# A change to a kernel

A Trainium2 kernel in raw Bass. Each change is traced through the code before it is run; then its result is given, and at the end why.

## The inputs

From the reference program:

~~~python
kernel_name = 'mk_adaln_attn_ffn_d2_seqx_r8_dee0a3'
~~~

The reference program's inputs, by name, type and shape:

~~~text
x: float32 [32, 32, 512]
cond_512: float32 [32, 64]
L0_cond_weights: float32 [4, 32, 32, 3]
L0_cond_biases: float32 [4, 32]
L0_cond_mod_w: float32 [4, 32, 64]
L0_cond_mod_b: float32 [4, 32]
L0_attn_Wqkv: float32 [6144, 512]
L0_attn_Wo: float32 [512, 4096]
L0_cond2_weights: float32 [4, 32, 32, 3]
L0_cond2_biases: float32 [4, 32]
L0_cond2_mod_w: float32 [4, 32, 64]
L0_cond2_mod_b: float32 [4, 32]
L0_ffn_weight: float32 [512, 512]
L0_ffn_lora_A: float32 [8, 512, 16]
L0_ffn_lora_B: float32 [8, 16, 512]
L0_ffn_gw1: float32 [32, 512]
L0_ffn_gb1: float32 [32]
L0_ffn_ln_gamma: float32 [32]
L0_ffn_ln_beta: float32 [32]
L0_ffn_gw2: float32 [8, 32]
L0_ffn_gb2: float32 [8]
L1_cond_weights: float32 [4, 32, 32, 3]
L1_cond_biases: float32 [4, 32]
L1_cond_mod_w: float32 [4, 32, 64]
L1_cond_mod_b: float32 [4, 32]
L1_attn_wq_a: float32 [128, 512]
L1_attn_q_a_ln_w: float32 [128]
L1_attn_wq_b: float32 [4096, 128]
L1_attn_wkv_a: float32 [96, 512]
L1_attn_kv_a_ln_w: float32 [32]
L1_attn_wkv_b: float32 [6144, 32]
L1_attn_wo: float32 [512, 4096]
L1_cond2_weights: float32 [4, 32, 32, 3]
L1_cond2_biases: float32 [4, 32]
L1_cond2_mod_w: float32 [4, 32, 64]
L1_cond2_mod_b: float32 [4, 32]
L1_ffn_W_base: float32 [512, 512]
L1_ffn_b_base: float32 [512]
L1_ffn_W_router: float32 [8, 512]
L1_ffn_A: float32 [8, 16, 512]
L1_ffn_B: float32 [8, 512, 16]
~~~

## The kernel

This version passes the check below. Parts that the changes do not touch are left out, as marked.

~~~python
import math
from contextlib import ExitStack
import numpy as np
# ... lines 4 to 9 stand in the diff
B, C, L = 32, 32, 512
P = 128
R = P // C
T = L // R
G = 4
NGROUP = B // G
TOK = B * C
NTILE = TOK // P
HALF = 512
NHALF = TOK // HALF
NET, LAYER, TAPS = 4, 4, 3
# ... lines 21 to 23 left out
HD, NH, NKV = 128, 32, 8
GQ = NH // NKV
# ... lines 26 to 43 left out
FFN_BANK = (4, 5, 6, 7, 0, 1, 2, 3)
# ... lines 45 to 69 left out
    return np.repeat(np.eye(R, dtype=np.float32), C, 0)
# ... lines 71 to 73 left out
NE, RANK, TOPK = 8, 16, 2
NGATE = 32
# ... lines 76 to 106 left out
        self.eng, self.sem, self.n = eng, sem, 0
# ... lines 108 to 112 left out
    def link(self, ins):
        self.mark(ins)
        self.wait()
# ... lines 116 to 123 stand in the diff
        stream = sb("stream", [P, B, T])
        xt = sb("xt", [P, R, TOK])
        wblk = sb("wblk", [P, NET, NBLKS, C])
        ident = sb("ident", [P, P])
# ... lines 128 to 131 left out
        cbias = sb("cbias", [P, NET, LAYER])
        NACT = 2 * G * (T + 2)
        acts = sb("acts", [P, 6 * NACT])
        act0, act1 = (acts[:, n * NACT:(n + 1) * NACT].rearrange("p (a g t) -> p a g t", a=2, g=G) for n in range(2))
# ... lines 136 to 147 stand in the diff
                self.at = 0
            def take(self, *shape, parts=P):
                n = int(np.prod(shape))
                v = arena[0:parts, self.at:self.at + n]
                self.at += n
                assert self.at <= ARENA, self.at
                if len(shape) == 1:
# ... lines 155 to 167 stand in the diff
        f1_in = sp0.take(R, NAT1)
        f1_out = sp0.take(R, P)
        f1_bias = sp0.take(1, R)
        sp1 = Spare()
        sp1.at = sp0.at
# ... lines 173 to 177 left out
        sp2.at = sp0.at
        late = sp2.take(4, TOK)
        sp3 = Spare()
        sp3.at = sp0.at
# ... lines 182 to 188 stand in the diff
        conv = Region()
        act4 = conv.take(2, G, T)
        setup = Region()
        setup.at = 2048
        wrep = setup.take(NET * LAYER, TAPS, C)
        factor = setup.take(TAPS, NBLKS)
        tmpw = setup.take(2, 12 * C)
# ... lines 196 to 203 left out
        dval = setup.take(NET * LAYER, B)
        att0 = Region()
        rot = att0.take(2, 2, HALF)
        qk = att0.take(1 + GQ, TOK)
# ... lines 208 to 214 stand in the diff
        nat = ffn.take(NTILE, NAT0)
        gate_a = ffn.take(NTILE, NGATE)
        gate_b = ffn.take(NTILE, NGATE)
        gate_p = ffn.take(NTILE, NE, NGATE)
# ... lines 219 to 234 left out
        rms = att1.take(4, NTILE)
        probs1 = att1.take(2, 16, C)
# ... lines 237 to 242 stand in the diff
        wo1 = att1b.take(2, GQ, R * P)
        probs1_t = fresh[:, :, :, :].rearrange("p b r c -> p (b r c)").rearrange(
            "p (a g j q) -> p a g j q", a=NTILE, g=GQ, j=G)
        made = fresh[:, :, :, :].rearrange("p b r c -> p (b r c)")
# ... lines 247 to 253 left out
        s_stream = [sem(f"stream_pair{i}_loaded") for i in range(NGROUP // 2)]
        s_const = sem("constants_made")
# ... lines 256 to 260 left out
        s_wblk = [sem(f"net{n}_conv_blocks_ready") for n in range(NET)]
# ... lines 262 to 267 left out
        s_turn = sem("conv_output_turned")
        s_xt = [sem(f"tokens_ready{p}") for p in range(2)]
# ... lines 270 to 278 stand in the diff
        s_score = sem("l0_scores_done")
        s_pull = sem("scores_turned")
# ... lines 281 to 283 left out
        s_exp = sem("exponentials_ready")
        s_recip = sem("row_sums_inverted")
# ... lines 286 to 292 stand in the diff
        s_nat = [sem(f"ffn{n}_token_products_done") for n in range(2)]
        s_natc = [sem(f"ffn{n}_token_products_copied") for n in range(2)]
# ... lines 295 to 306 left out
        s1_wo = [sem(f"l1_wo{p}_loaded") for p in range(2)]
# ... lines 308 to 330 left out
        s_back = [sem(f"stage{n}_turned_back") for n in range(4)]
        s_added = [sem(f"stage{n}_stream_updated") for n in range(4)]
        nets = [int(s[1]) for s in stages if s[0] == "c"]
        SOFT0 = 2 * NKV if "a0" in stages else 0
        def done(net, per):
            return nets.index(net) * per
# ... lines 337 to 344 stand in the diff
            for layer in range(LAYER):
                n, b = NBLK[layer], BLK0[layer]
                acc = wblk[:, net, b:b + n, :]
                t = tmp[:, 0:n * C].rearrange("p (n c) -> p n c", c=C)
                for k in range(TAPS):
                    w = wrep[:, net * LAYER + layer, k, :].unsqueeze(1).broadcast_to([P, n, C])
                    f = factor[:, k, b:b + n].unsqueeze(2).broadcast_to([P, n, C])
                    ch.link(eng.tensor_tensor(acc if k == 0 else t, w, f, ALU.mult))
                    if k:
                        last = eng.tensor_tensor(acc, acc, t, ALU.add)
                        if k < TAPS - 1:
                            ch.link(last)
                if layer < LAYER - 1:
                    ch.link(last)
            last.then_inc(s_wblk[net], 1)
        @block.sync
        def _(sp):
# ... lines 362 to 370 left out
            for i in range(NGROUP // 2):
                pair = slice(2 * i * G, 2 * (i + 1) * G)
                sp.dma_start(stream[:, pair, :], a["x"][:, pair, :]).then_inc(s_stream[i], 16)
            sp.dma_start(rope0[:, :, :], a["rope0"]).then_inc(s_const_loaded, 16)
# ... lines 375 to 392 stand in the diff
                sp.dma_start(f0_out, a["f0_out"]).then_inc(s_fw[0], 16)
                sp.dma_start(f0_rows[:, 0, :], a["f0_rows"]).then_inc(s_fw[0], 16)
            if "f1" in stages:
                sp.dma_start(f1_in, a["f1_in"]).then_inc(s_fw[1], 16)
                sp.dma_start(f1_out, a["f1_out"]).then_inc(s_fw[1], 16)
# ... lines 398 to 404 stand in the diff
                    sp.wait_ge(s_fdve[0], 4)
                sp.dma_start(a1_in, a["a1_in"]).then_inc(s1_w, 16)
# ... lines 407 to 412 left out
                if "f0" in stages:
                    sp.wait_ge(s_back[1], NGROUP)
# ... lines 415 to 420 left out
            if dump == "final":
                for i in range(NGROUP // 2):
                    pair = slice(2 * i * G, 2 * (i + 1) * G)
                    sp.wait_ge(s_added[3], 2 * i + 2)
                    sp.dma_start(out[:, pair, :], stream[:, pair, :]).then_inc(s_out, 16)
                sp.wait_ge(s_out, 16 * (NGROUP // 2))
            if dump == "stream":
                sp.wait_ge(s_added[nets[-1]], NGROUP)
                sp.dma_start(out, stream[:, :, :].rearrange("p b t -> p (b t)")).then_inc(s_out, 16)
                sp.wait_ge(s_out, 16)
            if dump == "xt":
                for p in range(2):
                    sp.wait_ge(s_xt[p], done(nets[-1], 4) + NGROUP // 2)
                sp.dma_start(out, xt[:, :, :].rearrange("p r n -> p (r n)")).then_inc(s_out, 16)
# ... lines 435 to 437 left out
        def _(pe):
# ... lines 439 to 446 left out
            def blk(net, layer, first, count=4):
                b = BLK0[layer] + first
# ... lines 449 to 456 stand in the diff
                    pe.wait_ge(s_in, done(net, 8) + g + 1)
                    x = act0[:, p]
# ... lines 459 to 463 left out
                for i in range(NGROUP // 2):
                    for p in range(2):
                        g = 2 * i + p
                        pe.wait_ge((s_eva, s_evd)[p][0], done(net, 4) + i + 1)
# ... lines 468 to 475 left out
                    for p in range(2):
                        g = 2 * i + p
                        pe.wait_ge(s_evd[1], done(net, 8) + g + 1)
# ... lines 479 to 487 left out
                    for p in range(2):
                        g = 2 * i + p
                        pe.wait_ge(s_eva[2], done(net, 8) + g + 1)
                        pe.wait_ge(s_evd[2], done(net, 8) + g + 1)
# ... lines 492 to 498 left out
                    for p in range(2):
                        g = 2 * i + p
                        pe.wait_ge((s_eva, s_evd)[p][3], done(net, 4) + i + 1)
                        if i:
                            pe.wait_ge(s_xt[p], done(net, 4) + i)
                        for j in range(G):
                            last = pe.transpose(ps[:, TURN[p], j * P:(j + 1) * P], act4[:, p, j, :], ident[:, :])
                        last.then_inc(s_turn, 1)
# ... lines 507 to 534 stand in the diff
                        if i:
                            pe.wait_ge(s_pull, 2 * (i - 1) + t + 1)
                        for m in range(4):
                            for j in range(G):
                                b = (4 * t + m) * G + j
                                last = pe.matmul(ps[32 * j:32 * j + 32, 3 + t, m * P:(m + 1) * P],
# ... lines 541 to 581 stand in the diff
                for p in range(2):
                    pe.wait_ge(s_xt[p], done(2 * n + 1, 4) + NGROUP // 2)
                pe.wait_ge(s_fw[n], 64)
# ... lines 585 to 591 left out
                def main(k):
                    half, r_out = k // 4, k % 4
# ... lines 594 to 596 left out
                def lora(k):
                    half, r_out = k // 4, k % 4
# ... lines 599 to 621 left out
            def attention1():
                for p in range(2):
                    pe.wait_ge(s_xt[p], done(2, 4) + NGROUP // 2)
                pe.wait_ge(s1_w, 80)
                pe.wait_ge(s1_wm, 48)
                def project(m):
                    o = ps[:, m // 2, (m % 2) * 256:(m % 2) * 256 + QA + QK1]
                    for r in range(R):
                        last = pe.matmul(o, xt[:, r, m * P:(m + 1) * P], a1_in[:, r, :],
                                         start=(r == 0), stop=(r == R - 1))
                    if m % 2:
                        last.then_inc(s1_nat, 1)
# ... lines 634 to 664 left out
                def queries(i, tiles):
                    for k in tiles:
                        if k >= 4 or i:
                            pe.wait_ge(s1_rot, 8 * i + k - 3)
                        g, half = k // 2, k % 2
# ... lines 670 to 683 left out
                def pv(i):
                    for half in range(2):
                        pe.wait_ge(s1_place, 2 * i + half + 1)
                        if i:
                            pe.wait_ge(s1_head, 2 * i + half - 1)
                        for m in range(4):
                            q = 4 * half + m
                            for g in range(GQ):
                                last = pe.matmul(ps[32 * g:32 * g + 32, 5 + half, m * P:(m + 1) * P],
                                                 values1[:, q, :], probs1_t[:, q, g, :, :].rearrange("k j q -> k (j q)"),
                                                 start=True, stop=True)
                        last.then_inc(s1_pv, 1)
# ... lines 696 to 713 left out
                for n in range(8):
                    half, r_out = n // 4, n % 4
# ... lines 716 to 719 left out
            def turn_back(stage, ready):
                for what, count in ready:
                    pe.wait_ge(what, count)
                for g in range(NGROUP):
# ... lines 724 to 728 left out
                    last.then_inc(s_back[stage], 1)
# ... lines 730 to 745 left out
        def _(act):
# ... lines 747 to 749 left out
            act.wait_ge(s_const, 2)
            act.activation(dval[:, :, :], ps[:, 1, :].rearrange("p (n b) -> p n b", b=B), ACT.Sqrt,
                           bias=eps[:, 0:1], scale=CONV_SCALE ** 2).then_inc(s_sqrt, 1)
            def conv_stack(net):
                if net == nets[0]:
                    act.wait_ge(s_scales, 1)
                for i in range(NGROUP // 2):
                    for layer, p in CONV_STEPS:
# ... lines 758 to 762 left out
                        dst = [act1[:, p], act2[:, p, 0], act3[:, p, 0], act4[:, p]][layer]
                        off = 0 if layer == 3 else 1
                        act.wait_ge(s_conv[layer], done(net, 16) + 2 * g + 1 if wide else done(net, 8) + g + 1)
                        for j in range(G):
                            b = g * G + j
                            bias = cbias[:, net, 3:4] if layer == 3 else mid_bias[:, net, layer, b:b + 1]
                            last = act.activation(dst[:, j, off:off + T], bank[:, j * T:(j + 1) * T],
                                                  ACT.Identity, bias=bias, scale=mid_scale[:, net, layer, b:b + 1])
# ... lines 771 to 800 stand in the diff
                    act.wait_ge(s_nat[n], q + 1)
                    act.activation(nat[:, 2 * q:2 * q + 2, 0:width],
                                   ps[:, q, :].rearrange("p (a b) -> p a b", a=2)[:, :, 0:width],
                                   ACT.Copy).then_inc(s_natc[n], 1)
# ... lines 805 to 816 left out
                for k in range(0, 8, 2):
                    half, r_out = k // 4, k % 4
# ... lines 819 to 823 left out
            def attention1():
                def copy_projection(q):
                    act.wait_ge(s1_nat, q + 1)
                    act.activation(nat1[:, 2 * q:2 * q + 2, :],
                                   ps[:, q, :].rearrange("p (a b) -> p a b", a=2)[:, :, 0:QA + QK1],
                                   ACT.Copy).then_inc(s1_natc, 1)
                def copy_query_weights(q):
                    act.wait_ge(s1_wq, q + 1)
                    act.activation(wq1[:, 16 * q:16 * q + 16, ROT:QK1],
                                   ps[:, 4 + q, :].rearrange("p (h l) -> p h l", l=LAT), ACT.Copy).then_inc(s1_wqc, 1)
# ... lines 834 to 875 left out
                for k in range(0, 8, 2):
                    half, r_out = k // 4, k % 4
# ... lines 878 to 893 left out
        def _(dve):
# ... lines 895 to 899 left out
            def zero_pads():
                rows_of = acts[:, :].rearrange("p (n t) -> p n t", t=T + 2)
                dve.memset(rows_of[:, :, 0:1], 0.0)
                dve.memset(rows_of[:, :, T + 1:T + 2], 0.0).then_inc(s_const, 1)
# ... lines 904 to 923 left out
            for k in range(3):
                src = s4 if k == 1 else d4
# ... lines 926 to 932 left out
            def conv_stack(net):
                for i in range(NGROUP // 2):
                    for layer, p in CONV_STEPS:
# ... lines 936 to 940 left out
                        dst = [act1[:, p], act2[:, p, 1], act3[:, p, 1], act4[:, p]][layer]
                        off = 0 if layer == 3 else 1
                        dve.wait_ge(s_conv[layer], done(net, 16) + 2 * g + 2 if wide else done(net, 8) + g + 1)
# ... lines 944 to 948 left out
                        if layer == 1:
# ... lines 950 to 953 left out
                            dve.wait_ge(s_eva[layer], done(net, 8) + g + 1)
                            end = act2[0:32, p, 0, :, 1]
                            last = dve.tensor_tensor(end, end, edge[0:32, net, samples], ALU.add)
# ... lines 957 to 963 stand in the diff
                    dve.transpose(probs[:, t, :, :].rearrange("p a b -> p (a b)"), ps[:, 3 + t, :])\
# ... lines 965 to 984 left out
            def attention0():
# ... lines 986 to 992 stand in the diff
                    x = ps[:, k % 3, :].rearrange("p (b s) -> p b s", s=C)
                    y = rot[:, k % 2, :, :].rearrange("p a (b s) -> p a b s", s=C)
                    dve.tensor_tensor(y[:, 0], x, cos.unsqueeze(1).broadcast_to([P, HALF // C, C]), ALU.mult)
                    for h in range(2):
                        src, dst = slice(64 * h, 64 * h + 64), slice(64 - 64 * h, 128 - 64 * h)
# ... lines 998 to 1005 stand in the diff
                        if i + 1 < NKV:
# ... lines 1007 to 1009 left out
                        if k == 3:
# ... lines 1011 to 1022 stand in the diff
                    x = stream[:, g * G:(g + 1) * G, :]
                    dve.tensor_tensor(x, ps[:, TURN[g % 2], :].rearrange("p (b t) -> p b t", t=T), x, ALU.add)\
                        .then_inc(s_added[stage], 1)
            def over(x, shape):
                return x.unsqueeze(len(shape) - 1).broadcast_to(shape)
            def choose(v, first, second, m1, m2, key, top):
                shape = [P, NTILE, NE]
# ... lines 1030 to 1038 left out
            def gate0():
                row = lambda k, n: f0_rows[:, 0, k:k + n]
                tiles = [P, NTILE, NGATE]
                shape = [P, NTILE, NE]
                per_tile = lambda x: x.unsqueeze(1).broadcast_to([P, NTILE, x.shape[-1]])
                dve.wait_ge(s_fw[0], 64)
# ... lines 1045 to 1050 left out
                dve.tensor_reduce(col[:, 1, :], gate_b, AX.X, ALU.add).then_inc(s_gate[0], 1)
# ... lines 1052 to 1086 left out
            def gate1():
                shape = [P, NTILE, NE]
# ... lines 1089 to 1104 left out
            def ffn(n):
                (gate0, gate1)[n]()
                for k in range(1, 8, 2):
                    half, r_out = k // 4, k % 4
                    dve.wait_ge(s_ffn[n], k + 1)
                    dst = fresh[:, half * 16:half * 16 + 16, r_out, :]
                    src = ps[:, FFN_BANK[k], :].rearrange("p (b c) -> p b c", c=C)
# ... lines 1112 to 1116 left out
            def attention1():
# ... lines 1118 to 1141 left out
                def rotate(i, k):
# ... lines 1143 to 1150 left out
                    for h in range(2):
                        src, dst = slice(32 * h, 32 * h + 32), slice(32 - 32 * h, 64 - 32 * h)
# ... lines 1153 to 1179 left out
                for k in range(1, 8, 2):
                    half, r_out = k // 4, k % 4
# ... lines 1182 to 1184 left out
            for st in stages:
                if st[0] == "c":
# ... lines 1187 to 1194 stand in the diff
                    add_back(1)
                if st == "a1":
# ... lines 1197 to 1205 left out
        def _(pool):
# ... lines 1207 to 1209 left out
            def conv_stack(net):
                for g in range(NGROUP):
# ... lines 1212 to 1215 left out
                    if g >= 2:
                        pool.wait_ge(s_conv[0], done(net, 8) + g - 1)
# ... lines 1218 to 1226 stand in the diff
                    pool.tensor_tensor(probs[:, t], probs[:, t], causal[:, :].unsqueeze(1)
                                       .broadcast_to([P, 16, C]), ALU.add).then_inc(s_masked, 1)
            def soft_shift(i, n0, probs, stat):
                for t in range(2):
                    pool.wait_ge(s_max, n0 + 2 * i + t + 1)
                    pool.tensor_tensor(probs[:, t], probs[:, t], stat[:, t, 0, :].unsqueeze(2)
                                       .broadcast_to([P, 16, C]), ALU.subtract).then_inc(s_shift, 1)
# ... lines 1234 to 1238 left out
            def attention1():
# ... lines 1240 to 1243 left out
                def rope_add(i, k):
# ... lines 1245 to 1248 left out
                    pool.tensor_tensor(q1[i % 2][0:QK1, k // 2, (k % 2) * HALF:(k % 2 + 1) * HALF],
                                       rot1[0:QK1, k % 2, 0, :], rot1[0:QK1, k % 2, 1, :],
                                       ALU.add).then_inc(s1_rope, 1)
# ... lines 1252 to 1262 left out
            def attention0():
                def rope_add(i, k):
                    n = 10 * i + k
                    pool.wait_ge(s_rot, n + 1)
                    if i and k == 0:
# ... lines 1268 to 1275 stand in the diff
                        if i + 1 < NKV:
                            rope_add(i + 1, k)
                        if k == 1:
# ... lines 1279 to 1291 stand in the diff
def lay_out(inp):
    a = {}
    a["x"] = inp["x"].reshape(B, C, T, R).transpose(3, 1, 0, 2).reshape(P, B, T)
    a["style"] = inp["cond_512"].T
    nets = ["L0_cond", "L0_cond2", "L1_cond", "L1_cond2"]
# ... lines 1297 to 1308 left out
    a["wrep"] = contracted.reshape(C, n, TAPS, C)
    qkv = inp["L0_attn_Wqkv"].reshape((NH + 2 * NKV) * HD, T, R)
# ... lines 1311 to 1317 stand in the diff
    def out_of(x):
        return x.reshape(T, R, x.shape[1]).transpose(2, 1, 0)
# ... lines 1320 to 1365 left out
~~~

## The check

Each version is built for the chip and then run in the instruction-level simulator with its race detector on. The run must end, and the outputs must be finite and agree with the reference within bounds. A version can fail by a data race, a semaphore race, a deadlock, NaN or inf, wrong values, a read of memory that it has not written, or a refusal by the build. The simulator fills memory that was never written with NaN and refuses most reads of bytes that still belong to an earlier tile. The race detector takes semaphore waits and drains, with what follows from them, as order. Queue order serves between TensorE's matmuls and transposes, except in the row-tile case below; on another engine it does not order a compute instruction's write after an earlier compute instruction's read, whatever the distance. It also counts as data races, when nothing orders them, two engines on one PSUM bank and 32-partition quadrant, reads included; two matmuls from different row tiles of one tiling mode into one bank and quadrant; and two Pool instructions in which different Q7 cores both read or both write the same 16 partitions, the cores being counted from each operand's start partition. A wait on an engine's compute instruction covers its earlier compute instructions. Most reads of SBUF or PSUM bytes last written under another tensor's name are refused, padding included.

## Change 1, to the kernel above

~~~diff
--- before.py
+++ after.py
@@ -4,6 +4,7 @@
 import concourse.bass as bass
 from concourse import mybir
 F32 = mybir.dt.float32
+F32R = mybir.dt.float32r
 ACT = mybir.ActivationFunctionType
 ALU = mybir.AluOpType
 AX = mybir.AxisListType
@@ -116,8 +117,14 @@
 def build(nc, a, out, stages=("c0", "a0", "c1", "f0", "c2", "a1", "c3", "f1"), dump="final"):
     ctx = ExitStack()
     with ctx:
+        place = {}
         def sb(name, shape):
-            return ctx.enter_context(nc.sbuf_tensor(name, shape, F32))
+            at = place[name] = -(-nc.sbuf_base // 32) * 32
+            t = ctx.enter_context(nc.sbuf_tensor(name, shape, F32))
+            assert nc.sbuf_base == at + 4 * int(np.prod(shape[1:]))
+            return t
+        def rounded(name, shape, where, skip=0):
+            return nc.alloc_sbuf_tensor_at(name, shape, F32R, offset=place[where] + 4 * skip)
         def sem(name):
             return ctx.enter_context(nc.semaphore(name))
         ps = ctx.enter_context(nc.psum_tensor("ps", [P, 8, 512], F32))
@@ -136,12 +143,18 @@
         act2, act3 = (acts[:, n * NACT:(n + 2) * NACT].rearrange("p (a h g t) -> p a h g t", a=2, h=2, g=G)
                       for n in (2, 4))
         fresh = sb("fresh", [P, B, R, C])
-        w_qkv = sb("w_qkv", [P, 2, R, 6 * HD])
-        w_o = sb("w_o", [P, GQ, R, P])
+        WPART = 7 * HD
+        w_l0 = sb("w_l0", [P, 2 * R * WPART + GQ * R * P])
+        w_hi = rounded("w_hi", [P, R, WPART], "w_l0")
+        w_lo = rounded("w_lo", [P, R, WPART], "w_l0", R * WPART)
+        wo_lo = rounded("wo_lo", [P, GQ, R, P], "w_l0", 2 * R * WPART)
+        wo_hi = rounded("wo_hi", [P, GQ, R, P], "acts", R * WPART)
+        xt_hi = rounded("xt_hi", [P, R, TOK], "xt")
+        xt_lo = rounded("xt_lo", [P, NGROUP, R, P], "stream")
         rope0 = sb("rope0", [P, 2, C])
         causal = sb("causal", [P, C])
         eps = sb("eps", [P, 1])
-        ARENA = 18560
+        ARENA = 18496
         arena = sb("arena", [P, ARENA])
         class Region:
             def __init__(self):
@@ -155,13 +168,14 @@
                     return v
                 names = "abcd"[:len(shape)]
                 return v.rearrange(f"p ({' '.join(names)}) -> p {' '.join(names)}", **dict(zip(names, shape)))
-        spare = w_qkv[:, :, :, :].rearrange("p a r n -> p (a r n)")
+        NSPARE = 12 * R * HD
+        spare = w_l0[:, 0:NSPARE]
         class Spare(Region):
             def take(self, *shape):
                 n = int(np.prod(shape))
                 v = spare[:, self.at:self.at + n]
                 self.at += n
-                assert self.at <= 2 * R * 6 * HD, self.at
+                assert self.at <= NSPARE, self.at
                 names = "abcd"[:len(shape)]
                 return v.rearrange(f"p ({' '.join(names)}) -> p {' '.join(names)}", **dict(zip(names, shape)))
         sp0 = Spare()
@@ -182,7 +196,7 @@
         nat1 = sp3.take(NTILE, QA + QK1)
         keys_n = sp3.take(NTILE, QK1)
         tmp_k = sp3.take(2, NTILE, QA)
-        f1_main = w_o
+        f1_main = w_l0[:, NSPARE:NSPARE + R * R * P].rearrange("p (a r t) -> p a r t", a=R, r=R)
         rank_const = sb("rank_const", [P, NE])
         ones = sb("ones", [P, P])
         rms_eps = sb("rms_eps", [P, 2])
@@ -208,7 +222,11 @@
         vals = att0.take(2, NTILE, HD)
         probs = att0.take(2, 16, C)
         probs_t = att0.take(NTILE, GQ, G, C)
-        heads = att0.take(GQ, TOK)
+        h_hi = rounded("h_hi", [P, GQ, HALF], "arena", att0.at)
+        h_lo = rounded("h_lo", [P, GQ, HALF], "arena", att0.at + GQ * HALF)
+        assert setup.at <= att0.at
+        stage0 = att0.take(R, WPART)
+        att0.take(2 * GQ * HALF - R * WPART)
         stat = att0.take(2, 2, 16)
         ffn = Region()
         ffn.at = 2048
@@ -237,6 +255,8 @@
         values1 = att1.take(NTILE, LAT)
         q1 = [att1.take(GQ, TOK),
               acts[:, 2 * NACT:2 * NACT + GQ * TOK].rearrange("p (g n) -> p g n", g=GQ)]
+        stage1 = acts[:, 0:R * WPART]
+        assert R * WPART + GQ * R * P <= 6 * NACT
         flat = acts[:, 0:2 * 16 * C].rearrange("p (t n q) -> p t n q", t=2, n=16)
         att1b = Region()
         att1b.at = att1.at - GQ * TOK
@@ -270,9 +290,13 @@
         s_out = sem("outputs_written")
         s_const_loaded = sem("tables_loaded")
         s_zero = sem("zeros_made")
-        s_w0 = [sem(f"l0_qkv_weights{p}_loaded") for p in range(2)]
-        s_wo = sem("l0_wo_loaded")
-        s_qkv = sem("l0_qkv_tile_done")
+        s_xhi = sem("l0_tokens_rounded")
+        s_wst = sem("l0_weights_loaded")
+        s_whi = sem("l0_weights_rounded")
+        s_wlo = sem("l0_weights_split")
+        s_again = sem("stream_loaded_again")
+        s_qkv = sem("l0_kq_tile_done")
+        s_vt = sem("l0_value_tile_done")
         s_rot = sem("l0_rotary_products_done")
         s_rope = sem("l0_rotary_sum_done")
         s_v = sem("l0_values_copied")
@@ -286,7 +310,8 @@
         s_prob = sem("probabilities_ready")
         s_pt = sem("probabilities_turned")
         s_pv = sem("l0_pv_done")
-        s_head = sem("l0_heads_copied")
+        s_hhi = sem("l0_heads_rounded")
+        s_head = sem("l0_heads_split")
         s_proj = sem("l0_projection_done")
         s_fresh = sem("l0_fresh_added")
         s_fw = [sem(f"ffn{n}_weights_loaded") for n in range(2)]
@@ -337,8 +362,18 @@
         block = ctx.enter_context(nc.Block())
         def tokens_of(g):
             return xt[:, :, g * P:(g + 1) * P].rearrange("t r (b c) -> t b r c", b=G)
+        def tokens_hi(g):
+            return xt_hi[:, :, g * P:(g + 1) * P].rearrange("t r (b c) -> t b r c", b=G)
+        def tokens_lo(g):
+            return xt_lo[:, g, :, :].rearrange("t r (b c) -> t b r c", b=G)
         def turned(p):
             return ps[:, TURN[p], :].rearrange("t (b r c) -> t b r c", b=G, r=R)
+        def part(i):
+            return 2 * i - 1 if i else 0
+        def part_o(i):
+            return min(2 * i + 2, 2 * NKV - 1)
+        def wcols(i):
+            return WPART if i % 2 == 0 else 5 * HD
         def latent(i):
             return xt[:, i, :] if i < R else late[:, i - R, :]
         def conv_blocks(eng, ch, tmp, net):
@@ -375,18 +410,24 @@
             sp.dma_start(causal[:, :], a["causal"]).then_inc(s_const_loaded, 16)
             sp.dma_start(rank_const[:, :], a["rank"]).then_inc(s_const_loaded, 16)
             if "a0" in stages:
+                sp.dma_start(stage0, a["w_qkv"][0]).then_inc(s_wst, 16)
+                def load_qkv(i):
+                    sp.wait_ge(s_wlo, part(i))
+                    n = wcols(i)
+                    sp.dma_start(stage1.rearrange("p (r n) -> p r n", r=R)[:, :, 0:n],
+                                 a["w_qkv"][i][:, :, 0:n]).then_inc(s_wst, 16)
+                for p in range(2):
+                    sp.wait_ge(s_xt[p], done(0, 4) + NGROUP // 2)
+                load_qkv(1)
                 for i in range(NKV):
-                    if i == 0:
-                        sp.dma_start(w_qkv[:, 0, :, :], a["w_qkv"][0]).then_inc(s_w0[0], 16)
-                    if i + 1 < NKV:
-                        if i >= 1:
-                            sp.wait_ge(s_qkv, 12 * i)
-                        sp.dma_start(w_qkv[:, (i + 1) % 2, :, :], a["w_qkv"][i + 1]).then_inc(s_w0[(i + 1) % 2], 16)
-                    if i >= 1:
-                        sp.wait_ge(s_proj, 8 * i)
-                    sp.dma_start(w_o[:, :, :, :], a["w_o"][i]).then_inc(s_wo, 16)
-            if "a0" in stages:
-                sp.wait_ge(s_qkv, 12 * NKV)
+                    sp.wait_ge(s_wlo, part_o(i))
+                    sp.dma_start(stage1[:, 0:GQ * R * P], a["w_o"][i].rearrange("d g r t -> d (g r t)"))\
+                        .then_inc(s_wst, 16)
+                    if i + 2 < NKV:
+                        load_qkv(i + 2)
+                sp.wait_ge(s_qkv, 10 * NKV)
+                sp.wait_ge(s_vt, 2 * NKV)
+                sp.dma_start(stream[:, :, :], a["x"]).then_inc(s_again, 16)
             if "f0" in stages:
                 sp.dma_start(f0_in, a["f0_in"]).then_inc(s_fw[0], 16)
                 sp.dma_start(f0_main, a["f0_main"]).then_inc(s_fw[0], 16)
@@ -398,7 +439,7 @@
                 sp.dma_start(f1_bias[:, 0, :], a["f1_bias"]).then_inc(s_fw[1], 16)
                 if "a0" in stages:
                     sp.wait_ge(s_proj, 8 * NKV)
-                sp.dma_start(f1_main[:, :, :, :], a["f1_main"]).then_inc(s_fw[1], 16)
+                sp.dma_start(f1_main, a["f1_main"]).then_inc(s_fw[1], 16)
             if "a1" in stages:
                 if "f0" in stages:
                     sp.wait_ge(s_fact[0], 4)
@@ -449,8 +490,8 @@
                 return wblk[:, net, b:b + count, :].rearrange("p n c -> p (n c)")
             def conv_stack(net):
                 pe.wait_ge(s_wblk[net], 1)
-                if net == NET - 1 and "a1" in stages:
-                    pe.wait_ge(s_const, 3)
+                if net in (1, 3) and f"a{net // 2}" in stages:
+                    pe.wait_ge(s_const, 3 + (net // 2 if "a0" in stages else 0))
                 def first(i, p):
                     g = 2 * i + p
                     o = ps[:, NARROW[p], :]
@@ -507,28 +548,42 @@
                         if g + 2 < NGROUP:
                             first(i + 1, p)
             def attention0(net):
-                def qkv(i):
-                    pe.wait_ge(s_w0[i % 2], 16 * (i // 2 + 1))
-                    for k in range(12):
-                        if k < 3 and i:
-                            pe.wait_ge(s_rot, 10 * i) if k == 0 else pe.wait_ge(s_v, 2 * (i - 1) + k)
+                def keys_queries(i, tiles):
+                    pe.wait_ge(s_wlo, part(i) + 1)
+                    for k in tiles:
+                        if k < 3 and i >= 2:
+                            pe.wait_ge(s_fresh, 8 * (i - 2) + (7, 8, 8)[k])
+                        if k < 3 and i == 1:
+                            pe.wait_ge(s_v, (4, 4, 4)[k])
                         if k >= 3:
                             pe.wait_ge(s_rot, 10 * i + k - 2)
-                        o = ps[:, k % 3, :]
-                        if k < 10:
-                            chunk, half = k // 2, k % 2
+                        chunk, half = k // 2, k % 2
+                        cols = slice(chunk * HD, (chunk + 1) * HD)
+                        for r in range(R):
+                            x_hi = xt_hi[:, r, half * HALF:(half + 1) * HALF]
+                            x_lo = xt_lo[:, half * G:(half + 1) * G, r, :]
+                            for n, (w, x) in enumerate(((w_hi, x_hi), (w_hi, x_lo), (w_lo, x_hi))):
+                                last = pe.matmul(ps[:, k % 3, :], w[:, r, cols], x,
+                                                 start=(r == 0 and n == 0), stop=(r == R - 1 and n == 2))
+                        last.then_inc(s_qkv, 1)
+                def values(i):
+                    for v in range(4):
+                        if v < 3 and i:
+                            pe.wait_ge(s_fresh, 8 * (i - 1) + 2 + v)
+                        if v < 3 and i == 0:
+                            pe.wait_ge(s_rot, (9, 10, 8)[v])
+                        if v == 3:
+                            pe.wait_ge(s_v, 2 * i + 1)
+                        for m in range(2):
+                            tile = 2 * v + m
                             for r in range(R):
-                                last = pe.matmul(o, w_qkv[:, i % 2, r, chunk * HD:(chunk + 1) * HD],
-                                                 xt[:, r, half * HALF:(half + 1) * HALF],
-                                                 start=(r == 0), stop=(r == R - 1))
-                        else:
-                            for m in range(4):
-                                tile = 4 * (k - 10) + m
-                                for r in range(R):
-                                    last = pe.matmul(o[:, m * HD:(m + 1) * HD], xt[:, r, tile * P:(tile + 1) * P],
-                                                     w_qkv[:, i % 2, r, 5 * HD:6 * HD],
-                                                     start=(r == 0), stop=(r == R - 1))
-                        last.then_inc(s_qkv, 1)
+                                x_hi = xt_hi[:, r, tile * P:(tile + 1) * P]
+                                x_lo = xt_lo[:, tile, r, :]
+                                for n, (x, w) in enumerate(((x_hi, w_hi), (x_hi, w_lo), (x_lo, w_hi))):
+                                    last = pe.matmul(ps[:, (2, 0, 1, 2)[v], m * 2 * HD:(m + 1) * 2 * HD], x,
+                                                     w[:, r, 5 * HD:7 * HD],
+                                                     start=(r == 0 and n == 0), stop=(r == R - 1 and n == 2))
+                        last.then_inc(s_vt, 1)
                 def scores(i):
                     pe.wait_ge(s_rope, 10 * (i + 1))
                     for t in range(2):
@@ -541,41 +596,51 @@
                                                  qk[:, 0, b * C:(b + 1) * C], qk[:, 1:1 + GQ, b * C:(b + 1) * C],
                                                  start=True, stop=True)
                         last.then_inc(s_score, 1)
-                def pv(i):
-                    if i:
-                        pe.wait_ge(s_fresh, 8 * i)
-                    pe.wait_ge(s_v, 2 * i + 2)
-                    for q in range(NTILE):
+                def pv(i, tiles):
+                    pe.wait_ge(s_v, 4 * (i // 2) + 4)
+                    for q in tiles:
                         if q % 4 == 0:
                             pe.wait_ge(s_pt, 2 * i + q // 4 + 1)
-                        if q >= 2:
+                        if i or q >= 2:
                             pe.wait_ge(s_head, 8 * i + q - 1)
                         pe.matmul(ps[:, 5 + q % 2, :], vals[:, i % 2, q, :],
                                   probs_t[:, q, :, :, :].rearrange("k g j q -> k (g j q)"),
                                   start=True, stop=True).then_inc(s_pv, 1)
-                def project(i):
-                    pe.wait_ge(s_wo, 16 * (i + 1))
-                    for n in range(8):
-                        half, r = n // 4, n % 4
-                        pe.wait_ge(s_head, 8 * i + (4, 7, 8)[n] if n < 3 else 8 * i + 8)
-                        if n >= 3:
-                            pe.wait_ge(s_fresh, 8 * i + n - 2)
+                def project(i, half):
+                    pe.wait_ge(s_wlo, part_o(i) + 1)
+                    pe.wait_ge(s_head, 8 * i + 4 * half + 4)
+                    for r in range(R):
+                        n = 4 * half + r
+                        if i or half:
+                            pe.wait_ge(s_fresh, 8 * i + n - 3)
+                        if half == 0 and r and i + 1 < NKV:
+                            pe.wait_ge(s_rot, 10 * (i + 1) + (9, 10, 8)[r - 1])
+                        if half and r and i % 2 and i + 1 < NKV:
+                            pe.wait_ge(s_v, 2 * (i + 1) + (4, 2, 3)[r - 1])
                         for g in range(GQ):
-                            last = pe.matmul(ps[:, (7, 5, 6)[n % 3], :], w_o[:, g, r, :],
-                                             heads[:, g, half * HALF:(half + 1) * HALF],
-                                             start=(g == 0), stop=(g == GQ - 1))
+                            for m, (w, x) in enumerate(((wo_hi, h_hi), (wo_hi, h_lo), (wo_lo, h_hi))):
+                                last = pe.matmul(ps[:, (7, 2, 0, 1)[r], :], w[:, g, r, :], x[:, g, :],
+                                                 start=(g == 0 and m == 0), stop=(g == GQ - 1 and m == 2))
                         last.then_inc(s_proj, 1)
                 for p in range(2):
                     pe.wait_ge(s_xt[p], done(net, 4) + NGROUP // 2)
-                qkv(0)
+                keys_queries(0, range(10))
+                values(0)
                 scores(0)
                 for i in range(NKV):
                     if i + 1 < NKV:
-                        qkv(i + 1)
-                    pv(i)
-                    project(i)
+                        keys_queries(i + 1, range(8))
+                    pv(i, range(4))
+                    if i + 1 < NKV:
+                        keys_queries(i + 1, range(8, 10))
+                    project(i, 0)
+                    pv(i, range(4, 6))
                     if i + 1 < NKV:
                         scores(i + 1)
+                    pv(i, range(6, 8))
+                    if i % 2 and i + 1 < NKV:
+                        values(i + 1)
+                    project(i, 1)
             def ffn(n):
                 w_in, width, lora_at = ((f0_in, NAT0, NGATE), (f1_in, NAT1, NE))[n]
                 w_main, w_out = ((f0_main, f0_out), (f1_main, f1_out))[n]
@@ -771,30 +836,55 @@
                         last.then_inc(s_eva[layer], 1)
                     g = 2 * i
                     act.wait_ge(s_turn, done(net, 8) + g + 1)
-                    act.activation(tokens_of(g), turned(0), ACT.Copy).then_inc(s_xt[0], 1)
+                    if net:
+                        act.activation(tokens_of(g), turned(0), ACT.Copy).then_inc(s_xt[0], 1)
+                    else:
+                        act.activation(tokens_hi(g), turned(0), ACT.Copy).then_inc(s_xhi, 1)
+                        act.wait_ge(s_wst, 16)
+                        act.activation(w_hi[:, i, :], stage0[:, i, :], ACT.Copy).then_inc(s_whi, 1)
             def attention0():
                 def values(i):
-                    for v in range(2):
-                        act.wait_ge(s_qkv, 12 * i + 11 + v)
-                        if i >= 2:
-                            act.wait_ge(s_pv, 8 * (i - 1))
-                        act.activation(vals[:, i % 2, 4 * v:4 * v + 4, :].rearrange("p a b -> p (a b)"),
-                                       ps[:, (10 + v) % 3, :], ACT.Copy).then_inc(s_v, 1)
+                    for v in range(4):
+                        act.wait_ge(s_vt, 2 * i + v + 1)
+                        if i:
+                            act.wait_ge(s_pv, 8 * i)
+                        act.activation(vals[:, :, 2 * v:2 * v + 2, :],
+                                       ps[:, (2, 0, 1, 2)[v], :].rearrange("p (m h d) -> p h m d", m=2, h=2),
+                                       ACT.Copy).then_inc(s_v, 1)
+                def round_qkv(i):
+                    act.wait_ge(s_wst, 16 * (part(i) + 1))
+                    act.wait_ge(s_qkv, 10 * i)
+                    act.wait_ge(s_vt, 4 * ((i - 1) // 2) + 4)
+                    n = wcols(i)
+                    stage = stage1.rearrange("p (r n) -> p r n", r=R)
+                    for r in range(R):
+                        act.activation(w_hi[:, r, 0:n], stage[:, r, 0:n], ACT.Copy).then_inc(s_whi, 1)
+                def round_o(i):
+                    act.wait_ge(s_wst, 16 * (part_o(i) + 1))
+                    if i:
+                        act.wait_ge(s_proj, 8 * i)
+                    for g in range(GQ):
+                        act.activation(wo_hi[:, g, :, :].rearrange("d r t -> d (r t)"),
+                                       stage1[:, g * R * P:(g + 1) * R * P], ACT.Copy).then_inc(s_whi, 1)
                 values(0)
+                round_qkv(1)
                 for i in range(NKV):
                     for t in range(2):
                         act.wait_ge(s_shift, 2 * i + t + 1)
                         x = probs[:, t, :, :].rearrange("p a b -> p (a b)")
                         act.activation(x, x, ACT.Exp, scale=R0_SCALE).then_inc(s_exp, 1)
-                    if i + 1 < NKV:
-                        values(i + 1)
+                    round_o(i)
                     for q in range(NTILE):
                         act.wait_ge(s_pv, 8 * i + q + 1)
-                        if i:
-                            act.wait_ge(s_proj, 8 * i)
-                        act.activation(heads[:, :, q * P:(q + 1) * P],
+                        if q % 4 == 0 and (i or q):
+                            act.wait_ge(s_proj, 8 * i + q)
+                        act.activation(h_hi[:, :, (q % 4) * P:(q % 4 + 1) * P],
                                        ps[:, 5 + q % 2, :].rearrange("d (g n) -> d g n", g=GQ),
-                                       ACT.Copy).then_inc(s_head, 1)
+                                       ACT.Copy).then_inc(s_hhi, 1)
+                    if i % 2 and i + 1 < NKV:
+                        values(i + 1)
+                    if i + 2 < NKV:
+                        round_qkv(i + 2)
             def ffn(n):
                 width = (NAT0, NAT1)[n]
                 for q in range(4):
@@ -957,7 +1047,15 @@
                         last.then_inc(s_evd[layer], 1)
                     g = 2 * i + 1
                     dve.wait_ge(s_turn, done(net, 8) + g + 1)
-                    dve.tensor_copy(tokens_of(g), turned(1)).then_inc(s_xt[1], 1)
+                    if net:
+                        dve.tensor_copy(tokens_of(g), turned(1)).then_inc(s_xt[1], 1)
+                        continue
+                    ch.link(dve.tensor_copy(tokens_hi(g), turned(1)))
+                    dve.tensor_tensor(tokens_lo(g), turned(1), tokens_hi(g).bitcast(F32), ALU.subtract)\
+                        .then_inc(s_xt[1], 1)
+                    dve.wait_ge(s_xhi, i + 1)
+                    dve.tensor_tensor(tokens_lo(g - 1), turned(0), tokens_hi(g - 1).bitcast(F32), ALU.subtract)\
+                        .then_inc(s_xt[0], 1)
             def soft_pull(i, n0, probs):
                 for t in range(2):
                     dve.wait_ge(s_score, n0 + 2 * i + t + 1)
@@ -986,7 +1084,7 @@
                 cos = rope0[:, 0, :]
                 sin = rope0[:, 1, :]
                 def rotate(i, k):
-                    dve.wait_ge(s_qkv, 12 * i + k + 1)
+                    dve.wait_ge(s_qkv, 10 * i + k + 1)
                     n = 10 * i + k
                     if n >= 2:
                         dve.wait_ge(s_rope, n - 1)
@@ -998,8 +1096,22 @@
                         last = dve.tensor_tensor(y[dst, 1], x[src],
                                                  sin[src].unsqueeze(1).broadcast_to([64, HALF // C, C]), ALU.mult)
                     last.then_inc(s_rot, 1)
+                def split_heads(i, tiles):
+                    for q in tiles:
+                        dve.wait_ge(s_hhi, 8 * i + q + 1)
+                        cols = slice((q % 4) * P, (q % 4 + 1) * P)
+                        dve.tensor_tensor(h_lo[:, :, cols], ps[:, 5 + q % 2, :].rearrange("d (g n) -> d g n", g=GQ),
+                                          h_hi[:, :, cols].bitcast(F32), ALU.subtract).then_inc(s_head, 1)
+                def add_projection(i, tiles):
+                    for n in tiles:
+                        half, r = n // 4, n % 4
+                        dve.wait_ge(s_proj, 8 * i + n + 1)
+                        dst = fresh[:, half * 16:half * 16 + 16, r, :]
+                        dve.tensor_tensor(dst, ps[:, (7, 2, 0, 1)[r], :].rearrange("p (b c) -> p b c", c=C), dst,
+                                          ALU.add).then_inc(s_fresh, 1)
                 for k in range(10):
                     rotate(0, k)
+                dve.wait_ge(s_zero, 2)
                 for i in range(NKV):
                     soft_pull(i, 0, probs)
                     for k in range(10):
@@ -1011,12 +1123,11 @@
                             soft_sum(i, 0, probs, stat)
                         if k == 6:
                             soft_turn(i, 0, probs, probs_t, s_pv, 8)
-                    for n in range(8):
-                        half, r = n // 4, n % 4
-                        dve.wait_ge(s_proj, 8 * i + n + 1)
-                        dst = fresh[:, half * 16:half * 16 + 16, r, :]
-                        dve.tensor_tensor(dst, ps[:, (7, 5, 6)[n % 3], :].rearrange("p (b c) -> p b c", c=C), dst,
-                                          ALU.add).then_inc(s_fresh, 1)
+                        if k == 7:
+                            split_heads(i, range(4))
+                    add_projection(i, range(4))
+                    split_heads(i, range(4, 8))
+                    add_projection(i, range(4, 8))
             def add_back(stage):
                 for g in range(NGROUP):
                     dve.wait_ge(s_back[stage], g + 1)
@@ -1187,8 +1298,10 @@
                     conv_stack(int(st[1]))
                 if st == "a0":
                     dve.wait_ge(s_const_loaded, 48)
-                    dve.wait_ge(s_zero, 2)
                     attention0()
+                    dve.wait_ge(s_wlo, 16)
+                    zero_pads()
+                    dve.wait_ge(s_again, 16)
                     add_back(0)
                 if st == "f0":
                     ffn(0)
@@ -1218,9 +1331,8 @@
                     pool.tensor_tensor(act0[:, g % 2, :, 1:T + 1], stream[:, g * G:(g + 1) * G, :],
                                        in_scale[:, net, 0, g * G:(g + 1) * G].unsqueeze(2).broadcast_to([P, G, T]),
                                        ALU.mult).then_inc(s_in, 1)
-                if net == nets[0]:
-                    for later in nets[1:]:
-                        conv_blocks(pool, ch, tmpw[:, 1, :], later)
+                    if net == nets[0] and g in (3, 5, 7) and (g - 1) // 2 < len(nets):
+                        conv_blocks(pool, ch, tmpw[:, 1, :], nets[(g - 1) // 2])
             def soft_mask(i, n0, probs):
                 for t in range(2):
                     pool.wait_ge(s_pull, n0 + 2 * i + t + 1)
@@ -1268,8 +1380,29 @@
                         pool.wait_ge(s_score, 2 * i)
                     pool.tensor_tensor(qk[:, k // 2, (k % 2) * HALF:(k % 2 + 1) * HALF], rot[:, k % 2, 0, :],
                                        rot[:, k % 2, 1, :], ALU.add).then_inc(s_rope, 1)
+                stage = stage1.rearrange("p (r n) -> p r n", r=R)
+                def split_qkv(i):
+                    n = wcols(i)
+                    src = stage if i else stage0
+                    for r in range(R):
+                        pool.wait_ge(s_whi, R * part(i) + r + 1)
+                        last = pool.tensor_tensor(w_lo[:, r, 0:n], src[:, r, 0:n], w_hi[:, r, 0:n].bitcast(F32),
+                                                  ALU.subtract)
+                    last.then_inc(s_wlo, 1)
+                def split_o(i):
+                    for g in range(GQ):
+                        pool.wait_ge(s_whi, R * part_o(i) + g + 1)
+                        last = pool.tensor_tensor(wo_lo[:, g, :, :].rearrange("d r t -> d (r t)"),
+                                                  stage1[:, g * R * P:(g + 1) * R * P],
+                                                  wo_hi[:, g, :, :].rearrange("d r t -> d (r t)").bitcast(F32),
+                                                  ALU.subtract)
+                    last.then_inc(s_wlo, 1)
+                split_qkv(0)
+                pool.memset(fresh[:, :, :, :], 0.0).then_inc(s_zero, 1)
+                pool.memset(probs_t[:, :, :, :, :], 0.0).then_inc(s_zero, 1)
                 for k in range(10):
                     rope_add(0, k)
+                split_qkv(1)
                 for i in range(NKV):
                     soft_mask(i, 0, probs)
                     for k in range(10):
@@ -1279,13 +1412,14 @@
                             soft_shift(i, 0, probs, stat)
                         if k == 4:
                             soft_scale(i, 0, probs, stat)
+                        if k == 7:
+                            split_o(i)
+                    if i + 2 < NKV:
+                        split_qkv(i + 2)
             for st in stages:
                 if st[0] == "c":
                     conv_stack(int(st[1]))
                 if st == "a0":
-                    pool.wait_ge(s_xt[1], done(0, 4) + NGROUP // 2)
-                    pool.memset(fresh[:, :, :, :], 0.0).then_inc(s_zero, 1)
-                    pool.memset(probs_t[:, :, :, :, :], 0.0).then_inc(s_zero, 1)
                     attention0()
                 if st == "a1":
                     attention1()
@@ -1311,7 +1445,8 @@
     q = qkv[:NH * HD].reshape(NKV, GQ, HD, T, R)
     k = qkv[NH * HD:(NH + NKV) * HD].reshape(NKV, 1, HD, T, R)
     v = qkv[(NH + NKV) * HD:].reshape(NKV, 1, HD, T, R)
-    a["w_qkv"] = np.concatenate([k, q, v], 1).transpose(0, 3, 4, 1, 2).reshape(NKV, T, R, 6 * HD)
+    v2 = np.concatenate([v, np.roll(v, -1, 0)], 1)
+    a["w_qkv"] = np.concatenate([k, q, v2], 1).transpose(0, 3, 4, 1, 2).reshape(NKV, T, R, 7 * HD)
     a["w_o"] = inp["L0_attn_Wo"].reshape(T, R, NKV, GQ, HD).transpose(2, 4, 3, 1, 0)
     def into(x):
         return x.reshape(x.shape[0], T, R).transpose(1, 2, 0)
~~~

### Trace

1. The diff in order.
- F32R is added. `sb` records addresses. `rounded` aliases F32R tensors over `w_l0`, `acts`, `xt`, `stream` and `arena`. ARENA goes from 18560 to 18496.
- `w_qkv` and `w_o` become `w_l0`. `f1_main` moves to `w_l0[6144:8192]`. `h_hi`, `h_lo` and `stage0` take the place of `heads`; `stage1` lies in `acts`.
- Semaphores s_xhi, s_wst, s_whi, s_wlo, s_again, s_vt and s_hhi are new.
- SP stages weights in 16 parts, then reloads `stream`. PE uses three products per term, paired values, and projections on banks 7, 2, 0, 1.
- ACT rounds. DVE and Pool subtract. DVE zeroes the pads again. Pool's conv blocks move to g = 3, 5, 7. The host layout gets a seventh column block.

2. Arena sum: rot 2048, qk 5120, vals 2048, probs 1024, probs_t 4096 give 14336. Then 4096 for the heads halves and 64 for `stat` give 18496, equal to ARENA. `stage0` has 3584 of the 4096. `acts` has 6·1040 = 6240 floats; stage1 3584 plus wo_hi 2048 is 5632. `w_l0` has 9216 floats against 8192 before, so SBUF grows by 4096 − 256 = 3840 bytes. The other tensors are partly left out, so the total cannot be formed. Whether `att1` and `ffn` fit 18496 is also left out.

3. Does the `sbuf_base` assertion hold for `eps`, 4 bytes? It expects an unpadded end and rounds the next start up to 32. That is builder behaviour the lines do not settle.

4. Parts: part(i) = 0, 1, 3, 5, 7, 9, 11, 13 and part_o(i) = 2, 4, ..., 14, 15. SP's order is qkv0, qkv1, o0, qkv2, o1, ..., qkv7, o6, o7. ACT rounds and Pool splits in that same order. Each part adds 4 to s_whi (R = GQ = 4) and 1 to s_wlo, total 16. A DMA for part n waits s_wlo ≥ n, so only one is in flight on s_wst; the mixed-completion hazard of the Trainium skill's DMA page cannot arise. `load_qkv(1)` also waits for s_xt = 4 twice, after PE's last read of the conv activations.

5. Conv 0, group pair i. ACT writes tokens_hi(2i) and increments s_xhi. DVE copies tokens_hi(2i+1) with `ch.link`, subtracts, then waits `s_xhi, i + 1` before reading turned(0). No same-bank read pair is left: ACT's read precedes. PE reuses the bank after s_xt, which DVE now raises. xt_lo[:, g] covers exactly stream rows 4g..4g+3 (512 floats), which Pool read before s_in of that group; s_turn follows. s_xt[0] is raised by DVE in net 0 and ACT later; ACT's first raise follows PE's wait for 4, so the two are ordered.

6. w_hi overwrite: round_qkv(i) waits s_qkv 10i and s_vt 4, 4, 8, 8, 12, 12, 16 for i = 1..7. Odd i loads 640 columns, so the value columns stay. values(2) is issued in iteration 1 and reads the i = 2 weights, and round_qkv(3) waits s_vt 8. w_lo is written only after s_whi, so it inherits these waits. `v2` puts v(i), v(i+1) in blocks 5 and 6; ACT's "p (m h d) -> p h m d" sends even heads to slot 0, and pv reads `i % 2`. Consistent.

7. Banks 0, 1, 2.
- values(0) waits s_rot 9, 10, 8 for banks 2, 0, 1, whose users were k = 8, 9, 7.
- keys_queries(1) waits s_v 4.
- keys_queries(i ≥ 2), bank 0, waits fresh 8(i−2)+7, which is r = 2 of half 1; bank 1 waits +8; bank 2 needs +6 and waits +8.
- project(i, 0) r = 1, 2, 3 waits s_rot +9, +10, +8.
- values(2) waits fresh 10, 11, 12, from project(1, 0) on banks 2, 0, 1; v = 3 waits s_v 5.
- project(1, 1) waits s_v 8, 6, 7 for banks 2, 0, 1.
- Bank 7 is covered by fresh 8i+n−3. In iteration 7 the banks' last users are project(6, 1), also covered.

8. Banks 5 and 6: ACT reads, then DVE after s_hhi, then PE after s_head 8i+q−1. For i = 1, q = 0 that is 7, tile 6 on bank 5. h_hi is rewritten at q = 4 after s_proj 8i+4 and at q = 0 after 8i; h_lo follows through s_hhi.

9. Can the queues lock? Iteration 0: PE issues keys_queries(1, 0..7), then pv tiles 0..3. DVE reaches soft_turn at k = 6 using only k ≤ 6, then rotate 7 and split_heads 0..3. ACT supplies s_hhi after round_o(0), which needs s_wlo 2; Pool did split_qkv(1) before its loop. PE then issues k = 8, 9 and project(0, 0), needing Pool's split_o(0) after rope_add(1, 7). DVE adds 0..3, and ACT proceeds to q = 4. scores(1) needs rope 20, available. Iteration 1 needs s_wlo 4: round_qkv(2) needs s_qkv 20, met in iteration 0. values(2) v = 3 needs ACT after its eighth h_hi, which needs only pv, already issued. Iteration 7: o7 needs s_wlo 15, the split of o6. No cycle.

10. Pool: is the last conv block's read of `tmpw` ordered before rope_add's write over it in `qk`? The last add is not linked, and queue order does not serve. split_qkv(0) increments s_wlo, PE waits for it, then s_qkv, s_rot and Pool's wait follow; a wait on a later Pool instruction covers the earlier one. At g = 3 Pool has waited s_conv[0] ≥ 2, after s_wblk[0], so the factors exist. tmpw between nets is guarded by the first `ch.link`.

11. The removed Pool wait on s_xt[1] before the memsets: split_qkv(0) waits s_whi 4, ACT's step after s_turn 7, past the setup phase. probs_t and fresh have no conv reader printed; earlier users of `fresh` are left out. DVE waits s_zero 2 before using either.

12. After attention 0: DVE waits s_wlo 16 before zero_pads. It has also had s_proj 64, so stage1 and wo_hi are free. s_const becomes 3, then 4 with attention 1, matching `3 + (net // 2 ...)` for nets 1 and 3. SP reloads `stream` after s_qkv 80 and s_vt 16 (4 runs of 4), and DVE waits s_again before add_back, so those bytes carry the name `stream` again. f1_main over wo_lo waits s_proj 64. Pool's later act0 write follows s_added if its omitted stream wait stands.

13. Operands: every F32R matmul pairs F32R with F32R, and each such tensor is written as F32R by ACT, DVE or Pool. Pool touches no PSUM; each DVE subtract has one PSUM input. xt_lo as a [4, 128] moving operand into 512 columns matches scores' existing style. In `values`, the m = 0 group is closed before m = 1 starts in the bank, which the PSUM page of the Trainium skill allows, since first_mm clears bits and not data. Dropping only lo·lo keeps precision.

14. No printed line gives a fault. The riskiest new access is the `stream` alias xt_lo, closed by the s_again wait; the remaining risk is build space and the base assertion. The forecast is a pass.

Verdict before the run: it passes the check (chance of passing: 77 in 100).

### Result

The version passed the check.

## Why change 1 passed

A near version deadlocked:

~~~text
DeadlockException: Deadlock detected!
simulate(): machine quiescent with 37 timeline(s) still parked — deadlock:
  core 0 I-5254: parked on SemWait { wait: SyncWait { sync_type: semaphore, id: 155, ant_name: Some("l0_pv_done"), wait_mode: sem_ge_imm, wait_value: Some(1), wait_reg: None }, receive_overhead_ns: 8 }
  core 0 I-6525: parked on SemWait { wait: SyncWait { sync_type: semaphore, id: 141, ant_name: Some("l0_kq_tile_done"), wait_mode: sem_ge_imm, wait_value: Some(19), wait_reg: None }, receive_overhead_ns: 11 }
[cut]
~~~

From that version to this one:

~~~diff
--- before.py
+++ after.py
@@ -1085,5 +1085,5 @@
                 sin = rope0[:, 1, :]
                 def rotate(i, k):
-                    dve.wait_ge(s_qkv, 12 * i + k + 1)
+                    dve.wait_ge(s_qkv, 10 * i + k + 1)
                     n = 10 * i + k
                     if n >= 2:
~~~

The easiest place to break is the loop among PE, DVE and ACT in attention 0. PE issues `keys_queries(i + 1, range(8))` and then `pv(i, range(4))`, which waits for `s_pt` from `soft_turn`. DVE calls `soft_turn` at k = 6, after rotating tile 6 of the next head. Eight tiles of head 1 bring `s_qkv` to 10 + 8 = 18. With `dve.wait_ge(s_qkv, 10 * i + k + 1)`, rotations 6 and 7 need 17 and 18. Both are met before PE blocks in `pv`. PE's own wait for k = 7, `10 * i + k - 2` = 15, is met by rotation 4 of head 1.

The near version kept the old stride, `12 * i + k + 1`. At i = 1, k = 5 this asks for 18 and passes; k = 6 asks for 19, the value in the message for `l0_kq_tile_done`. PE raises it to 19 only in `keys_queries(i + 1, range(8, 10))`, after `pv`. So DVE does not reach `soft_turn`, PE gets no `s_pt`, and ACT stays at `s_pv` ≥ 1, the message's `l0_pv_done` wait. PE's parked wait is in the cut part, so that link comes from the code. The deciding rule also comes from the code: a wait may count only what its producer increments before it depends on what the waiter does after that wait.

On a chip. No chip run of this version is shown, and a pass in the simulator leaves that open.

The trace in hindsight. Step 9 decided it: it walked iteration 0 through PE, DVE, ACT and Pool and placed `soft_turn` ahead of tiles 8 and 9. It did not work out the value in `rotate`'s own wait, 17 at i = 1, k = 6, where the near version asks for 19.

Step 3 left the `nc.sbuf_base` assertion open and step 2 the SBUF total and the `att1` and `ffn` regions; the build's pass settles these. Steps 11 and 12 leaned on left-out lines: earlier users of `fresh`, and Pool's wait on the stream. The check found no fault there.

To carry over. When a change alters how many increments a producer makes per iteration, recompute every wait on that semaphore with the new stride. Then check that each value is reached before the producer blocks on something the waiter supplies only after that wait.
